# A change to a kernel

A Trainium2 kernel in Tile. Each change is traced through the code before it is run; then its result is given, and at the end why.

## The inputs

From the reference program:

~~~python
kernel_name = 'mk_sandwich_d1_jaxref_r4_b2c2d7'
_drawn_inputs = setup_inputs
def setup_inputs(seed: int=0):
    np.random.seed(seed)
    _w = jnp.asarray
    def _L0_attn_setup():
        import jax, jax.numpy as jnp
        import numpy as np
        import math
        B, T, D = (4, 1024, 512)
        H = 16
        HD = D // H
        L = 64
        K_TOP = 4
        key = jax.random.key(seed)
        ks = jax.random.split(key, 10)
        lim = 1.0 / math.sqrt(D)
        u = lambda k, shape: jax.random.uniform(k, shape, jnp.float32, -lim, lim)
        return {'hidden_states': jax.random.normal(ks[0], (B, T, D), jnp.float32), 'Wq': u(ks[1], (D, D)), 'bq': u(ks[2], (D,)), 'Wk': u(ks[3], (D, D)), 'bk': u(ks[4], (D,)), 'Wv': u(ks[5], (D, D)), 'bv': u(ks[6], (D,)), 'Wo': u(ks[7], (D, D)), 'bo': u(ks[8], (D,)), 'latent_keys': jax.random.normal(ks[9], (L, D), jnp.float32) * 0.1}
    _L0_attn_in = _L0_attn_setup()
    def _L0_ffn_setup():
        import jax, jax.numpy as jnp
        import numpy as np
        D_MODEL = 512
        D_EXPERT = 2048
        EPS = 1e-08
        def ternary_quant(w):
            scale = jnp.mean(jnp.abs(w)) + EPS
            q = jnp.clip(jnp.round(w / scale), -1.0, 1.0) * scale
            return w + jax.lax.stop_gradient(q - w)
        key = jax.random.key(seed)
        k_x, k_up, k_gate, k_down = jax.random.split(key, 4)
        std_in = 1.0 / np.sqrt(D_MODEL)
        std_exp = 1.0 / np.sqrt(D_EXPERT)
        return {'x': jax.random.normal(k_x, (4, 512, D_MODEL), dtype=jnp.float32), 'W_up': jax.random.normal(k_up, (D_EXPERT, D_MODEL), dtype=jnp.float32) * std_in, 'W_gate': jax.random.normal(k_gate, (D_EXPERT, D_MODEL), dtype=jnp.float32) * std_in, 'W_down': jax.random.normal(k_down, (D_MODEL, D_EXPERT), dtype=jnp.float32) * std_exp}
    _L0_ffn_in = _L0_ffn_setup()
    _d = {'L0_attn_hidden_states': _L0_attn_in['hidden_states'], 'L0_attn_Wq': _L0_attn_in['Wq'], 'L0_attn_bq': _L0_attn_in['bq'], 'L0_attn_Wk': _L0_attn_in['Wk'], 'L0_attn_bk': _L0_attn_in['bk'], 'L0_attn_Wv': _L0_attn_in['Wv'], 'L0_attn_bv': _L0_attn_in['bv'], 'L0_attn_Wo': _L0_attn_in['Wo'], 'L0_attn_bo': _L0_attn_in['bo'], 'L0_attn_latent_keys': _L0_attn_in['latent_keys'], 'L0_ffn_W_up': _L0_ffn_in['W_up'], 'L0_ffn_W_gate': _L0_ffn_in['W_gate'], 'L0_ffn_W_down': _L0_ffn_in['W_down']}
    _x0 = _d['L0_attn_hidden_states']
    _d['L0_attn_hidden_states'] = jax.random.normal(jax.random.fold_in(jax.random.key(seed), 1), (2, 2048, 512), dtype=_x0.dtype)
    del _x0
    return _d
def setup_inputs(seed=0):
    import zlib
    import numpy as np
    out = dict(_drawn_inputs(seed))
    spreads = {}
    factors = {'L0_attn_bq': 3.303}
    for name, (base, spread) in spreads.items():
        noise = np.random.default_rng([zlib.crc32(name.encode()), seed]).standard_normal(out[name].shape)
        drawn = base * np.exp(spread * noise) if base else spread * noise
        out[name] = jnp.asarray(drawn.astype(out[name].dtype))
    for name, factor in factors.items():
        out[name] = (out[name] * factor).astype(out[name].dtype)
    return out
~~~

## The kernel

This version passes the check below. Lines that stand in the diff are not repeated here, as marked.

~~~python
import math
from contextlib import ExitStack
import concourse.bass as bass
import concourse.tile as tile
from concourse import mybir
from concourse.masks import make_identity
from concourse._compat import with_exitstack
F32 = mybir.dt.float32
F32R = mybir.dt.float32r
AF = mybir.ActivationFunctionType
ALU = mybir.AluOpType
AX = mybir.AxisListType
P = 128
H = 16
HD = 32
L = 64
K_TOP = 4
LN_EPS = 1e-5
QUANT_EPS = 1e-8
MAGIC = 1.5 * 2.0**23
PAD = -3.0e38
TAKEN = -3.2e38
@with_exitstack
def latent_attention_ternary_glu(
    ctx: ExitStack,
    tc: tile.TileContext,
    x_in: bass.AP,
    wqT: bass.AP,
    wvT: bass.AP,
    woT: bass.AP,
    bqv: bass.AP,
    bo: bass.AP,
    latk: bass.AP,
    latv: bass.AP,
    wuT: bass.AP,
    wgT: bass.AP,
    wdT: bass.AP,
    out: bass.AP,
):
    nc = tc.nc
    NT, D = x_in.shape
    E = wuT.shape[1]
    DC = D // P
    EC = E // P
    TB = 512
    TT = TB // P
# ... lines 47 to 70 stand in the diff
    bqv_sb = wpool.tile([P, 2, DC], F32, name="bqv_sb")
    bo_sb = wpool.tile([P, D], F32, name="bo_sb")
    lk = wpool.tile([P, DC, 2 * L], F32, name="lk")
    lv = wpool.tile([P, H // 2, HP], F32, name="lv")
    nc.sync.dma_start(out=wq, in_=wqT.rearrange("(c p) n -> p c n", p=P))
    nc.sync.dma_start(out=lk, in_=latk)
    nc.sync.dma_start(out=bqv_sb, in_=bqv)
    nc.sync.dma_start(out=wv, in_=wvT.rearrange("(c p) n -> p c n", p=P))
# ... lines 79 to 104 stand in the diff
    nc.gpsimd.memset(ones, 1.0)
    minus_half = wpool.tile([P, TT], F32, name="minus_half")
    nc.gpsimd.memset(minus_half, -0.5)
    minus_magic = wpool.tile([P, 1], F32, name="minus_magic")
# ... lines 109 to 124 stand in the diff
        nc.vector.tensor_scalar(sc, total, 1.0 / (P * DC * CH), QUANT_EPS, ALU.mult, ALU.add)
# ... lines 126 to 196 stand in the diff
                    nc.tensor.matmul(
                        pls[pr][:, t * P : (t + 1) * P],
# ... lines 199 to 370 stand in the diff
    from concourse.bass_utils import run_bass_kernel_spmd
    a = {k.removeprefix("L0_attn_").removeprefix("L0_ffn_"): np.asarray(v) for k, v in inputs.items()}
    x = a["hidden_states"]
    B, T, D = x.shape
    lat = a["latent_keys"].reshape(L, H, HD)
    latk = np.zeros((P, D // P, 2 * L), lat.dtype)
    latv = np.zeros((P, H // 2, 2 * HD), lat.dtype)
    for h in range(H):
        c, j = divmod(h, P // HD)
        i = h % 2
        latk[j * HD : (j + 1) * HD, c, i * L : (i + 1) * L] = lat[:, h, :].T
        latv[i * L : (i + 1) * L, h // 2, i * HD : (i + 1) * HD] = lat[:, h, :]
    arrays = {
        "x": x.reshape(B * T, D),
        "wqT": a["Wq"].T,
        "wvT": a["Wv"].T,
        "woT": a["Wo"].T,
        "bqv": np.stack([a["bq"].reshape(-1, P).T, a["bv"].reshape(-1, P).T], axis=1),
        "bo": a["bo"].reshape(1, D),
        "latk": latk,
        "latv": latv,
        "wuT": a["W_up"].T,
        "wgT": a["W_gate"].T,
        "wdT": a["W_down"].T,
    }
    arrays = {f"in_{k}": np.ascontiguousarray(v) for k, v in arrays.items()}
    nc = bacc.Bacc("TRN2", target_bir_lowering=False, num_devices=1, dynamic_dma_scratch_size=1024)
    args = [
        nc.dram_tensor(k, v.shape, mybir.dt.from_np(v.dtype), kind="ExternalInput").ap()
        for k, v in arrays.items()
    ]
    args.append(nc.dram_tensor("out_x", (B * T, D), F32, kind="ExternalOutput").ap())
    with tile.TileContext(nc) as tc:
        latent_attention_ternary_glu(tc, *args)
    r = run_bass_kernel_spmd(nc, [arrays], core_ids=[0])
    return r.results[0]["out_x"].reshape(B, T, D)
~~~

## The check

Each version is built for the chip and then run in the instruction-level simulator with its race detector on. The run must end, and the outputs must be finite and agree with the reference within bounds. A version can fail by a data race, a semaphore race, a deadlock, NaN or inf, wrong values, a read of memory that it has not written, or a refusal by the build. The simulator fills memory that was never written with NaN and refuses most reads of bytes that still belong to an earlier tile. Tile gives a tile its slot at its first write; tiles of one tag take their slots in the order in which the code first writes them, while other ready work may be reordered; a deadlock over slots is found when the kernel is built.

## Change 1, to the kernel above

~~~diff
--- before.py
+++ after.py
@@ -47,24 +47,30 @@
     NB = NT // TB
     G = 2 * TT
     HP = P // 2
-    LW = L + K_TOP
     wpool = ctx.enter_context(tc.tile_pool(name="weights", bufs=1))
     work = ctx.enter_context(tc.tile_pool(name="work", bufs=2))
     small = ctx.enter_context(tc.tile_pool(name="small", bufs=4))
     ps_at = ctx.enter_context(tc.tile_pool(name="ps_at", bufs=2, space=bass.MemoryType.PSUM))
     ps_up = ctx.enter_context(tc.tile_pool(name="ps_up", bufs=1, space=bass.MemoryType.PSUM))
     ps_acc = ctx.enter_context(tc.tile_pool(name="ps_acc", bufs=TT, space=bass.MemoryType.PSUM))
+    ctx.enter_context(tc.manual_schedule())
     def at_psum(name):
         return ps_at.tile([P, 512], F32, tag="at", name=name)
+    def acc_psum(name):
+        return ps_acc.tile([P, D], F32, tag="acc", name=name)
+    def transposed(tag, name, dtype):
+        return work.tile([P, DC, TB], dtype, tag=tag, name=name, bufs=2)
+    def skip(tag, name):
+        transposed(tag, f"skip_{tag}_{name}", F32)
+    x_tiles = {}
     def load_x(b):
-        tiles = []
+        x_tiles[b] = []
         for t in range(TT):
-            xt = work.tile([P, D], F32, tag="x", name=f"x_{b}_{t}", bufs=8)
+            xt = work.tile([P, D], F32, tag="x", name=f"x_{b}_{t}", bufs=3 * TT)
             r = b * TB + t * P
             nc.sync.dma_start(out=xt, in_=x_in[r : r + P, :])
-            tiles.append(xt)
-        return tiles
-    x_tiles = {0: load_x(0)}
+            x_tiles[b].append(xt)
+    load_x(0)
     wq = wpool.tile([P, DC, D], F32, name="wq")
     wv = wpool.tile([P, DC, D], F32, name="wv")
     wo = wpool.tile([P, DC, D], F32, name="wo")
@@ -79,26 +85,27 @@
     nc.sync.dma_start(out=lv, in_=latv)
     nc.sync.dma_start(out=bo_sb, in_=bo.to_broadcast([P, D]))
     CH = E
+    hT_0 = transposed("X", "hT_0", F32)
+    attnT_0 = transposed("Y", "attnT_0", F32)
     raw = {"u": [], "g": [], "d": []}
-    for c in range(DC):
-        w = wpool.tile([P, CH], F32, tag="chunk", name=f"raw_u_{c}", bufs=3 * DC)
-        nc.sync.dma_start(out=w, in_=wuT[c * P : (c + 1) * P, :])
-        raw["u"].append(w)
-    for c in range(DC):
-        w = wpool.tile([P, CH], F32, tag="chunk", name=f"raw_g_{c}", bufs=3 * DC)
-        nc.sync.dma_start(out=w, in_=wgT[c * P : (c + 1) * P, :])
-        raw["g"].append(w)
+    for n, src in (("u", wuT), ("g", wgT)):
+        for c in range(DC):
+            w = wpool.tile([P, CH], F32, tag="chunk", name=f"raw_{n}_{c}", bufs=3 * DC)
+            nc.sync.dma_start(out=w, in_=src[c * P : (c + 1) * P, :])
+            raw[n].append(w)
     nc.sync.dma_start(out=wo, in_=woT.rearrange("(c p) n -> p c n", p=P))
     for c in range(DC):
         if c < DC - 1:
             w = wpool.tile([P, CH], F32, tag="chunk", name=f"raw_d_{c}", bufs=3 * DC)
         else:
-            w = work.tile([P, CH], F32, tag="hT", name=f"raw_d_{c}", bufs=4)
+            w = work.tile([P, CH], F32, tag="X", name=f"raw_d_{c}", bufs=2)
         nc.sync.dma_start(
             out=w.rearrange("p (c n) -> p c n", n=D),
             in_=wdT[c * E // 4 : (c + 1) * E // 4, :].rearrange("(c p) n -> p c n", p=P),
         )
         raw["d"].append(w)
+    junk = work.tile([P, CH], F32, tag="Y", name="junk", bufs=2)
+    load_x(1)
     ident = wpool.tile([P, P], F32, name="ident")
     make_identity(nc, ident)
     ones = wpool.tile([P, P], F32, name="ones")
@@ -109,16 +116,13 @@
     nc.gpsimd.memset(minus_magic, -MAGIC)
     tern = {"u": [], "g": [], "d": []}
     scales = {}
-    def ternary(n):
-        chunks = raw[n]
-        part = small.tile([P, DC], F32, tag="wpart", name=f"part_{n}")
-        for c, w in enumerate(chunks):
-            nc.vector.tensor_reduce(
-                part[:, c : c + 1], w, AX.X, ALU.add, apply_absolute_value=True
-            )
-            yield
+    inverses = {}
+    sums = {n: wpool.tile([P, DC], F32, name=f"sums_{n}") for n in raw}
+    def sum_abs(n, c):
+        nc.scalar.activation(junk, raw[n][c], AF.Abs, accum_out=sums[n][:, c : c + 1])
+    def scale(n):
         tot = at_psum(f"tot_{n}")
-        nc.tensor.matmul(tot[:, :DC], lhsT=ones, rhs=part, start=True, stop=True)
+        nc.tensor.matmul(tot[:, :DC], lhsT=ones, rhs=sums[n], start=True, stop=True)
         total = small.tile([P, 1], F32, tag="wtotal", name=f"total_{n}")
         nc.vector.tensor_reduce(total, tot[:, :DC], AX.X, ALU.add)
         sc = wpool.tile([P, 1], F32, name=f"scale_{n}")
@@ -126,71 +130,83 @@
         scales[n] = sc
         inv = wpool.tile([P, 1], F32, name=f"inv_{n}")
         nc.vector.reciprocal(inv, sc)
-        for c, w in enumerate(chunks):
-            nc.vector.tensor_scalar(w, w, inv, MAGIC, ALU.mult, ALU.add)
-            q = wpool.tile([P, CH], F32R, tag="chunk", name=f"tern_{n}_{c}", bufs=3 * DC)
-            nc.scalar.activation(q, w, AF.Sign, bias=minus_magic)
-            tern[n].append(q)
-            yield
-    def ln_stats(srcs, name, scale=None):
-        n = len(srcs)
-        mv = small.tile([P, n, 2], F32, tag="mv", name=f"mv_{name}")
-        for i, s in enumerate(srcs):
-            st = small.tile([P, 6], F32, tag="st", name=f"st_{name}_{i}")
-            nc.vector.bn_stats(st, s)
-            nc.vector.bn_aggr(mv[:, i, :], st)
-        rs = small.tile([P, n], F32, tag="rs", name=f"rs_{name}")
-        square = 1.0 if scale is None else scale[1]
-        nc.gpsimd.tensor_scalar(rs, mv[:, :, 1], square, LN_EPS, ALU.mult, ALU.add)
-        nc.gpsimd.tensor_tensor(rs, rs, minus_half[:, :n], ALU.pow)
-        if scale is not None:
-            nc.gpsimd.tensor_scalar(rs, rs, scale[0], 0.0, ALU.mult, ALU.add)
-        return mv, rs
-    def ln_apply(dst, src, mv, rs, i):
-        nc.vector.tensor_scalar(
-            dst, src, mv[:, i, 0:1], rs[:, i : i + 1], ALU.subtract, ALU.mult
-        )
-    def ln_transposed(srcs, name, split):
-        mv, rs = ln_stats(srcs, name)
-        hT = work.tile([P, DC, TB], F32R if split else F32, tag="hT", name=f"hT_{name}", bufs=4)
-        lT = work.tile([P, DC, TB], F32R, tag="hT", name=f"lT_{name}", bufs=4) if split else None
-        for t in range(TT):
-            h = work.tile([P, D], F32, tag="row", name=f"h_{name}_{t}", bufs=3)
-            ln_apply(h, srcs[t], mv, rs, t)
-            pt = at_psum(f"pt_{name}_{t}")
-            for c in range(DC):
-                nc.tensor.transpose(pt[:, c * P : (c + 1) * P], h[:, c * P : (c + 1) * P], ident)
-            dst = hT[:, :, t * P : (t + 1) * P]
-            src = pt.rearrange("p (c k) -> p c k", k=P)
-            if split:
+        inverses[n] = inv
+    def rounded(n, c, engine):
+        w = raw[n][c]
+        engine.tensor_scalar(w, w, inverses[n], MAGIC, ALU.mult, ALU.add)
+    def sign(n, c):
+        q = wpool.tile([P, CH], F32R, tag="chunk", name=f"tern_{n}_{c}", bufs=3 * DC)
+        nc.scalar.activation(q, raw[n][c], AF.Sign, bias=minus_magic)
+        tern[n].append(q)
+    class Norm:
+        def __init__(self, name):
+            self.name = name
+            self.mv = small.tile([P, TT, 2], F32, tag="mv", name=f"mv_{name}")
+            self.rs = small.tile([P, TT], F32, tag="rs", name=f"rs_{name}")
+        def stats(self, t, src):
+            st = small.tile([P, 6], F32, tag="st", name=f"st_{self.name}_{t}")
+            nc.vector.bn_stats(st, src)
+            nc.vector.bn_aggr(self.mv[:, t, :], st)
+        def rstd(self, lo, hi, scale=None):
+            rs = self.rs[:, lo:hi]
+            square = 1.0 if scale is None else scale[1]
+            nc.gpsimd.tensor_scalar(rs, self.mv[:, lo:hi, 1], square, LN_EPS, ALU.mult, ALU.add)
+            nc.gpsimd.tensor_tensor(rs, rs, minus_half[:, : hi - lo], ALU.pow)
+            if scale is not None:
+                nc.gpsimd.tensor_scalar(rs, rs, scale[0], 0.0, ALU.mult, ALU.add)
+        def apply(self, dst, src, t):
+            nc.vector.tensor_scalar(
+                dst, src, self.mv[:, t, 0:1], self.rs[:, t : t + 1], ALU.subtract, ALU.mult
+            )
+    def row(name):
+        return work.tile([P, D], F32, tag="row", name=name, bufs=4)
+    def transpose_row(h, name):
+        pt = at_psum(f"pt_{name}")
+        for c in range(DC):
+            nc.tensor.transpose(pt[:, c * P : (c + 1) * P], h[:, c * P : (c + 1) * P], ident)
+        return pt.rearrange("p (c k) -> p c k", k=P)
+    class Attention:
+        def __init__(self, b, hT=None, attnT=None):
+            self.b = b
+            self.x = x_tiles[b]
+            self.hT = hT
+            self.attnT = attnT
+            self.norm_a = Norm(f"a{b}")
+            self.norm_o = Norm(f"o{b}")
+            self.norm_f = Norm(f"f{b}")
+            self.rows = {}
+            self.qT, self.w, self.top, self.m8, self.left, self.wT, self.pv = ({} for _ in range(7))
+            self.po = {}
+        def a_stats(self, t):
+            self.norm_a.stats(t, self.x[t])
+        def a_rstd(self, lo, hi):
+            self.norm_a.rstd(lo, hi)
+        def a_apply(self, t):
+            self.rows["a", t] = row(f"h_a{self.b}_{t}")
+            self.norm_a.apply(self.rows["a", t], self.x[t], t)
+        def a_trans(self, t, engine=None):
+            if self.hT is None:
+                self.hT = transposed("X", f"hT_{self.b}", F32)
+                skip("X", self.b)
+            src = transpose_row(self.rows.pop(("a", t)), f"a{self.b}_{t}")
+            dst = self.hT[:, :, t * P : (t + 1) * P]
+            if engine is nc.vector:
+                nc.vector.tensor_copy(dst, src)
+            else:
                 nc.scalar.copy(dst, src)
-                nc.vector.tensor_tensor(
-                    lT[:, :, t * P : (t + 1) * P], src, dst.bitcast(F32), ALU.subtract
-                )
-            elif t % 2 == 0:
-                nc.scalar.copy(dst, src)
-            else:
-                nc.vector.tensor_copy(dst, src)
-            if t % 2 == 1:
-                yield
-        return (hT, lT) if split else hT
-    h2T = {}
-    def attention(b):
-        x = x_tiles[b]
-        hT = yield from ln_transposed(x, f"a{b}", False)
-        attnT = work.tile([P, DC, TB], F32, tag="hT", name=f"attnT_{b}", bufs=4)
-        def logits(c):
-            nm = f"{b}_{c}"
+        def q(self, c):
+            nm = f"{self.b}_{c}"
             pq = at_psum(f"pq_{nm}")
             for k in range(DC):
                 nc.tensor.matmul(
-                    pq, lhsT=wq[:, k, c * P : (c + 1) * P], rhs=hT[:, k, :],
+                    pq, lhsT=wq[:, k, c * P : (c + 1) * P], rhs=self.hT[:, k, :],
                     start=(k == 0), stop=(k == DC - 1),
                 )
-            qT = work.tile([P, TB], F32, tag="qT", name=f"qT_{nm}", bufs=2)
-            nc.scalar.activation(qT, pq, AF.Identity, bias=bqv_sb[:, 0, c : c + 1])
-            ws = []
-            pls = [at_psum(f"pl_{nm}_{pr}") for pr in range(2)]
+            self.qT[c] = work.tile([P, TB], F32, tag="qT", name=f"qT_{nm}", bufs=1)
+            nc.scalar.activation(self.qT[c], pq, AF.Identity, bias=bqv_sb[:, 0, c : c + 1])
+        def l(self, c):
+            qT = self.qT.pop(c)
+            pls = [at_psum(f"pl_{self.b}_{c}_{pr}") for pr in range(2)]
             for t in range(TT):
                 for pr in range(2):
                     rows = slice(pr * HP, (pr + 1) * HP)
@@ -199,172 +215,382 @@
                         lhsT=qT[rows, t * P : (t + 1) * P], rhs=lk[rows, c, :],
                         start=True, stop=True, tile_position=(pr * HP, 0),
                     )
-            for hf, pl in enumerate(pls):
-                w = work.tile([P, G, LW], F32, tag="w", name=f"w_{nm}_{hf}", bufs=2)
-                left = work.tile([P, G, LW], F32, tag="left", name=f"left_{nm}_{hf}", bufs=1)
-                m8 = small.tile([P, G, 8], F32, tag="m8", name=f"m8_{nm}_{hf}")
-                ri = small.tile([P, G], F32, tag="ri", name=f"ri_{nm}_{hf}")
-                nc.gpsimd.memset(w[:, :, L:LW], PAD)
+            for pr in range(2):
+                i = 2 * c + pr
+                self.w[i] = work.tile([P, G, L], F32, tag="w", name=f"w_{self.b}_{i}", bufs=4)
                 nc.scalar.activation(
-                    w[:, :, 0:L], pl.rearrange("p (g l) -> p g l", l=L), AF.Copy,
+                    self.w[i], pls[pr].rearrange("p (g l) -> p g l", l=L), AF.Copy,
                     scale=1.0 / math.sqrt(HD),
                 )
-                for g in range(G):
-                    nc.vector.max(m8[:, g, :], w[:, g, 0:L])
-                nc.vector.memset(m8[:, :, K_TOP:8], PAD)
-                for g in range(G):
-                    nc.vector.match_replace(left[:, g, :], m8[:, g, :], w[:, g, :], TAKEN)
-                top = m8[:, :, 0:1]
-                nc.vector.tensor_tensor(
-                    w[:, :, 0:L], w[:, :, 0:L], top.to_broadcast([P, G, L]), ALU.subtract
-                )
-                nc.vector.tensor_tensor(
-                    w[:, :, L:LW], m8[:, :, 0:K_TOP], top.to_broadcast([P, G, K_TOP]),
-                    ALU.subtract,
-                )
-                nc.scalar.activation(w, w, AF.Exp)
-                nc.vector.tensor_reduce(ri, w[:, :, L:LW], AX.X, ALU.add)
-                nc.vector.reciprocal(ri, ri)
-                nc.vector.scalar_tensor_tensor(
-                    w[:, :, 0:L], left[:, :, 0:L], TAKEN, w[:, :, 0:L], ALU.is_equal, ALU.mult
-                )
-                pk = work.tile([P, G, L], F32, tag="pk", name=f"pk_{nm}_{hf}", bufs=4)
-                nc.vector.tensor_tensor(
-                    pk, w[:, :, 0:L],
-                    ri.rearrange("p (g o) -> p g o", o=1).to_broadcast([P, G, L]), ALU.mult,
-                )
-                ws.append(pk)
-            return ws
-        def values(c, ws):
-            nm = f"{b}_{c}"
-            wT = work.tile([P, 2, TB], F32, tag="wT", name=f"wT_{nm}", bufs=1)
+        def m(self, i):
+            m8 = small.tile([P, G, 8], F32, tag="m8", name=f"m8_{self.b}_{i}")
+            self.m8[i] = m8
+            for g in range(G):
+                nc.vector.max(m8[:, g, :], self.w[i][:, g, :])
+            nc.vector.memset(m8[:, :, K_TOP:8], PAD)
+        def r(self, i):
+            w, m8 = self.w[i], self.m8.pop(i)
+            left = work.tile([P, G, L], F32, tag="left", name=f"left_{self.b}_{i}", bufs=1)
+            self.left[i] = left
+            for g in range(G):
+                nc.vector.match_replace(left[:, g, :], m8[:, g, :], w[:, g, :], TAKEN)
+            best = m8[:, :, 0:1]
+            nc.vector.tensor_tensor(w, w, best.to_broadcast([P, G, L]), ALU.subtract)
+            self.top[i] = small.tile([P, G, K_TOP], F32, tag="top", name=f"top_{self.b}_{i}")
+            nc.vector.tensor_tensor(
+                self.top[i], m8[:, :, 0:K_TOP], best.to_broadcast([P, G, K_TOP]), ALU.subtract
+            )
+        def e(self, i):
+            nc.scalar.activation(self.top[i], self.top[i], AF.Exp)
+            nc.scalar.activation(self.w[i], self.w[i], AF.Exp)
+        def n(self, i):
+            w = self.w[i]
+            ri = small.tile([P, G], F32, tag="ri", name=f"ri_{self.b}_{i}")
+            nc.vector.tensor_reduce(ri, self.top.pop(i), AX.X, ALU.add)
+            nc.vector.reciprocal(ri, ri)
+            nc.vector.scalar_tensor_tensor(
+                w, self.left.pop(i), TAKEN, w, ALU.is_equal, ALU.mult
+            )
+            nc.vector.tensor_tensor(
+                w, w, ri.rearrange("p (g o) -> p g o", o=1).to_broadcast([P, G, L]), ALU.mult
+            )
+        def t(self, c):
+            nm = f"{self.b}_{c}"
+            self.wT[c] = work.tile([P, 2, TB], F32, tag="wT", name=f"wT_{nm}", bufs=1)
             for pr in range(2):
+                w = self.w.pop(2 * c + pr)
                 pw = at_psum(f"pw_{nm}_{pr}")
                 for t in range(TT):
                     nc.tensor.transpose(
-                        pw[:, t * P : (t + 1) * P], ws[pr][:, 2 * t : 2 * t + 2, :], ident
+                        pw[:, t * P : (t + 1) * P], w[:, 2 * t : 2 * t + 2, :], ident
                     )
-                if pr == 0:
-                    nc.scalar.copy(wT[:, pr, :], pw)
-                else:
-                    nc.vector.tensor_copy(wT[:, pr, :], pw)
-            pv = at_psum(f"pv_{nm}")
+                nc.scalar.copy(self.wT[c][:, pr, :], pw)
+        def v(self, c):
+            if self.attnT is None:
+                self.attnT = transposed("Y", f"attnT_{self.b}", F32)
+                skip("Y", self.b)
+            self.pv[c] = at_psum(f"pv_{self.b}_{c}")
             for k in range(DC):
                 nc.tensor.matmul(
-                    pv, lhsT=wv[:, k, c * P : (c + 1) * P], rhs=hT[:, k, :],
+                    self.pv[c], lhsT=wv[:, k, c * P : (c + 1) * P], rhs=self.hT[:, k, :],
                     start=(k == 0), stop=False,
                 )
+        def y(self, c):
+            pv, wT = self.pv.pop(c), self.wT.pop(c)
             for pr in range(2):
                 nc.tensor.matmul(
                     pv[pr * HP : (pr + 1) * HP, :], lhsT=lv[:, 2 * c + pr, :], rhs=wT[:, pr, :],
                     start=False, stop=True, tile_position=(0, pr * HP),
                 )
-            nc.vector.tensor_scalar(
-                attnT[:, c, :], pv, bqv_sb[:, 1, c : c + 1], None, ALU.add
+            nc.scalar.activation(
+                self.attnT[:, c, :], pv, AF.Identity, bias=bqv_sb[:, 1, c : c + 1]
             )
-        ws = {0: logits(0)}
-        yield
-        for c in range(1, DC):
-            ws[c] = logits(c)
-            yield
-            values(c - 1, ws.pop(c - 1))
-            yield
-        yield
-        values(DC - 1, ws.pop(DC - 1))
-        yield
-        for hf in range(TT // 2):
-            os = []
-            for t in (2 * hf, 2 * hf + 1):
-                po = at_psum(f"po_{b}_{t}")
-                for c in range(DC):
+        def o(self, t, chunks=range(DC), psum=at_psum):
+            if t not in self.po:
+                self.po[t] = psum(f"po_{self.b}_{t}")
+            for c in chunks:
+                nc.tensor.matmul(
+                    self.po[t], lhsT=self.attnT[:, c, t * P : (t + 1) * P], rhs=wo[:, c, :],
+                    start=(c == 0), stop=(c == DC - 1),
+                )
+        def o_bias(self, t):
+            o = self.rows["o", t] = row(f"o_{self.b}_{t}")
+            nc.vector.tensor_tensor(o, self.po.pop(t), bo_sb, ALU.add)
+            self.norm_o.stats(t, o)
+        def o_rstd(self, lo, hi):
+            self.norm_o.rstd(lo, hi)
+        def o_apply(self, t, engine=nc.gpsimd):
+            o = self.rows.pop(("o", t))
+            self.norm_o.apply(o, o, t)
+            engine.tensor_tensor(self.x[t], self.x[t], o, ALU.add)
+        def f_stats(self, t):
+            self.norm_f.stats(t, self.x[t])
+        def f_rstd(self, lo, hi):
+            self.norm_f.rstd(lo, hi)
+        def f_apply(self, t):
+            self.rows["f", t] = row(f"h_f{self.b}_{t}")
+            self.norm_f.apply(self.rows["f", t], self.x[t], t)
+        def f_alloc(self):
+            self.hi = transposed("X", f"hT_f{self.b}", F32R)
+            self.lo = transposed("Y", f"lT_f{self.b}", F32R)
+        def f_trans(self, t):
+            src = transpose_row(self.rows.pop(("f", t)), f"f{self.b}_{t}")
+            dst = self.hi[:, :, t * P : (t + 1) * P]
+            nc.scalar.copy(dst, src)
+            nc.vector.tensor_tensor(
+                self.lo[:, :, t * P : (t + 1) * P], src, dst.bitcast(F32), ALU.subtract
+            )
+    class Experts:
+        def __init__(self, b, parts):
+            self.b = b
+            self.parts = parts
+            self.pu, self.pg, self.h, self.hid = {}, {}, {}, {}
+            self.norm = Norm(f"y{b}")
+        def up(self, n, e):
+            p = ps_up.tile([P, TB], F32, tag=n, name=f"p{n}_{self.b}_{e}")
+            for k in range(DC):
+                for i, part in enumerate(self.parts):
                     nc.tensor.matmul(
-                        po, lhsT=attnT[:, c, t * P : (t + 1) * P], rhs=wo[:, c, :],
-                        start=(c == 0), stop=(c == DC - 1),
+                        p, lhsT=tern[n][k][:, e * P : (e + 1) * P], rhs=part[:, k, :],
+                        start=(k == 0 and i == 0), stop=(k == DC - 1 and i == 1),
                     )
-                o = work.tile([P, D], F32, tag="row", name=f"o_{b}_{t}", bufs=3)
-                nc.vector.tensor_tensor(o, po, bo_sb, ALU.add)
-                os.append(o)
-            mv, rs = ln_stats(os, f"o{b}_{hf}")
-            for i, o in enumerate(os):
-                ln_apply(o, o, mv, rs, i)
-                xt = x[2 * hf + i]
-                nc.gpsimd.tensor_tensor(xt, xt, o, ALU.add)
-            yield
-        h2T[b] = yield from ln_transposed(x, f"f{b}", True)
-    def feed_forward(b, others):
-        parts = h2T.pop(b)
-        acc = [
-            ps_acc.tile([P, D], F32, tag="acc", name=f"acc_{b}_{t}") for t in range(TT)
-        ]
-        def down(e, hid):
+            (self.pu if n == "u" else self.pg)[e] = p
+        def tanh(self, e):
+            self.h[e] = work.tile([P, TB], F32, tag="hid", name=f"h_{self.b}_{e}", bufs=2)
+            nc.scalar.activation(self.h[e], self.pu[e], AF.Tanh, scale=half_u[0])
+        def silu(self, e):
+            nc.vector.scalar_tensor_tensor(
+                self.h[e], self.h[e], 1.0, self.pu.pop(e), ALU.add, ALU.mult
+            )
+        def gate(self, e):
+            nc.vector.tensor_tensor(self.h[e], self.h[e], self.pg.pop(e), ALU.mult)
+        def high(self, e):
+            hi = work.tile([P, TB], F32R, tag="hid_hi", name=f"hi_{self.b}_{e}", bufs=2)
+            nc.scalar.copy(hi, self.h[e])
+            self.hid[e] = [hi]
+        def low(self, e):
+            lo = work.tile([P, TB], F32R, tag="hid_lo", name=f"lo_{self.b}_{e}", bufs=2)
+            nc.vector.tensor_tensor(lo, self.h.pop(e), self.hid[e][0].bitcast(F32), ALU.subtract)
+            self.hid[e].append(lo)
+        def down(self, e):
+            if e == 0:
+                self.acc = [acc_psum(f"acc_{self.b}_{t}") for t in range(TT)]
             wd = tern["d"][e // DC][:, (e % DC) * D : (e % DC + 1) * D]
+            hid = self.hid.pop(e)
             for t in range(TT):
                 for i, part in enumerate(hid):
                     nc.tensor.matmul(
-                        acc[t], lhsT=part[:, t * P : (t + 1) * P], rhs=wd,
+                        self.acc[t], lhsT=part[:, t * P : (t + 1) * P], rhs=wd,
                         start=(e == 0 and i == 0), stop=(e == EC - 1 and i == 1),
                     )
-        before = None
-        for e in range(EC):
-            pu = ps_up.tile([P, TB], F32, tag="up", name=f"pu_{b}_{e}")
-            pg = ps_up.tile([P, TB], F32, tag="gate", name=f"pg_{b}_{e}")
-            for n, p in (("u", pu), ("g", pg)):
-                for k in range(DC):
-                    for i, part in enumerate(parts):
-                        nc.tensor.matmul(
-                            p, lhsT=tern[n][k][:, e * P : (e + 1) * P], rhs=part[:, k, :],
-                            start=(k == 0 and i == 0), stop=(k == DC - 1 and i == 1),
-                        )
-            h = work.tile([P, TB], F32, tag="hid", name=f"h_{b}_{e}", bufs=2)
-            hi = work.tile([P, TB], F32R, tag="hid_hi", name=f"hi_{b}_{e}", bufs=2)
-            lo = work.tile([P, TB], F32R, tag="hid_lo", name=f"lo_{b}_{e}", bufs=2)
-            nc.scalar.activation(h, pu, AF.Tanh, scale=half_u[0])
-            nc.vector.scalar_tensor_tensor(h, h, 1.0, pu, ALU.add, ALU.mult)
-            nc.vector.tensor_tensor(h, h, pg, ALU.mult)
-            nc.scalar.copy(hi, h)
-            nc.vector.tensor_tensor(lo, h, hi.bitcast(F32), ALU.subtract)
-            if before is not None:
-                down(*before)
-            before = (e, (hi, lo))
-            next(others, None)
-        down(*before)
-        x = x_tiles.pop(b)
-        mv, rs = ln_stats(acc, f"y{b}", out_scale)
-        for t in range(TT):
-            y = work.tile([P, D], F32, tag="row", name=f"y_{b}_{t}", bufs=3)
-            ln_apply(y, acc[t], mv, rs, t)
-            nc.gpsimd.tensor_tensor(x[t], x[t], y, ALU.add)
-            r = b * TB + t * P
-            nc.sync.dma_start(out=out[r : r + P, :], in_=x[t])
+        def y_stats(self, t):
+            self.norm.stats(t, self.acc[t])
+        def y_rstd(self, lo, hi):
+            self.norm.rstd(lo, hi, out_scale)
+        def y_out(self, t, engine=nc.gpsimd):
+            x = x_tiles[self.b][t]
+            y = row(f"y_{self.b}_{t}")
+            self.norm.apply(y, self.acc[t], t)
+            engine.tensor_tensor(x, x, y, ALU.add)
+            r = self.b * TB + t * P
+            nc.sync.dma_start(out=out[r : r + P, :], in_=x)
     half_u = []
     out_scale = []
-    def prepare():
-        yield from ternary("u")
-        half = wpool.tile([P, 1], F32, name="half_u")
-        nc.vector.tensor_scalar_mul(half, scales["u"], 0.5)
-        half_u.append(half)
-        yield from ternary("g")
-        yield from ternary("d")
-        first = wpool.tile([P, 1], F32, name="out_scale")
-        square = wpool.tile([P, 1], F32, name="out_square")
-        nc.vector.tensor_scalar(first, half, scales["g"], scales["d"], ALU.mult, ALU.mult)
-        nc.vector.tensor_tensor(square, first, first, ALU.mult)
-        out_scale.extend((first, square))
-    prep = prepare()
-    for _ in attention(0):
-        for _ in range(2):
-            next(prep, None)
-    for _ in prep:
-        pass
+    A = Attention(0, hT_0, attnT_0)
+    for t in range(TT):
+        A.a_stats(t)
+        if t % 2:
+            A.a_rstd(t - 1, t + 1)
+    for t in range(TT):
+        A.a_apply(t)
+        A.a_trans(t, nc.vector if t % 2 else nc.scalar)
+    A.q(0)
+    sum_abs("u", 0)
+    A.l(0)
+    sum_abs("u", 1)
+    A.q(1)
+    A.m(0)
+    A.r(0)
+    A.e(0)
+    sum_abs("u", 2)
+    sum_abs("u", 3)
+    for i in range(8):
+        c = i // 2
+        if i < 7:
+            A.m(i + 1)
+        A.n(i)
+        if i < 7:
+            A.r(i + 1)
+            A.e(i + 1)
+        if i % 2 == 0:
+            if c < DC - 1:
+                A.l(c + 1)
+        else:
+            A.t(c)
+            if c + 2 < DC:
+                A.q(c + 2)
+            A.v(c)
+            A.y(c)
+            for t in range(TT):
+                A.o(t, [c], acc_psum)
+        if i == 0:
+            scale("u")
+            half = wpool.tile([P, 1], F32, name="half_u")
+            nc.vector.tensor_scalar_mul(half, scales["u"], 0.5)
+            half_u.append(half)
+            for k in range(DC):
+                rounded("u", k, nc.gpsimd)
+        elif i == 1:
+            sum_abs("g", 0)
+            sum_abs("g", 1)
+        elif i == 2:
+            sign("u", 0)
+            sum_abs("g", 2)
+        elif i == 3:
+            sum_abs("g", 3)
+            sign("u", 1)
+            scale("g")
+            for k in range(DC):
+                rounded("g", k, nc.gpsimd)
+        elif i == 4:
+            sign("u", 2)
+            sign("u", 3)
+        elif i == 5:
+            sign("g", 0)
+            sign("g", 1)
+        elif i == 6:
+            sign("g", 2)
+            sum_abs("d", 0)
+        else:
+            sign("g", 3)
+            sum_abs("d", 1)
+            sum_abs("d", 2)
+            sum_abs("d", 3)
+    nxt = Attention(1)
+    A.o_bias(0)
+    A.o_bias(1)
+    A.o_rstd(0, 2)
+    A.o_bias(2)
+    A.o_bias(3)
+    A.o_rstd(2, 4)
+    for t in range(TT):
+        nxt.a_stats(t)
+    nxt.a_rstd(0, 4)
+    for t in range(TT):
+        A.o_apply(t, nc.vector if t % 2 else nc.gpsimd)
+    for t in range(TT):
+        A.f_stats(t)
+        if t % 2:
+            A.f_rstd(t - 1, t + 1)
+    A.f_alloc()
+    for t in range(TT):
+        A.f_apply(t)
+    for t in range(TT):
+        A.f_trans(t)
+    scale("d")
+    first = wpool.tile([P, 1], F32, name="out_scale")
+    square = wpool.tile([P, 1], F32, name="out_square")
+    nc.vector.tensor_scalar(first, half, scales["g"], scales["d"], ALU.mult, ALU.mult)
+    nc.vector.tensor_tensor(square, first, first, ALU.mult)
+    out_scale.extend((first, square))
+    for k in range(DC):
+        rounded("d", k, nc.gpsimd)
+    def pieces(A, after):
+        at = {(e, k): [] for e in range(EC) for k in range(4)}
+        def put(e, k, f, *args):
+            at[e, k].append(lambda: f(*args))
+        put(0, 0, A.a_apply, 0)
+        put(0, 0, A.a_apply, 1)
+        put(0, 1, A.a_trans, 0)
+        put(0, 1, A.a_trans, 1)
+        put(0, 1, A.a_apply, 2)
+        put(0, 1, A.a_apply, 3)
+        put(0, 2, A.a_trans, 2)
+        put(0, 2, A.a_trans, 3)
+        put(1, 0, A.q, 0)
+        put(1, 1, A.l, 0)
+        put(2, 0, A.q, 1)
+        put(2, 2, A.l, 1)
+        put(3, 0, A.q, 2)
+        put(4, 0, A.q, 3)
+        put(5, 1, A.l, 2)
+        put(7, 1, A.l, 3)
+        for i in range(8):
+            put(2 + i, 0, A.m, i)
+            put(2 + i, 2, A.r, i)
+            put(3 + i, 3, A.e, i)
+            put(3 + i, 1, A.n, i)
+        for c in range(DC):
+            put(4 + 2 * c, 2, A.t, c)
+            put(5 + 2 * c, 0, A.v, c)
+            put(5 + 2 * c, 0, A.y, c)
+        put(11, 1, A.o, 0)
+        put(11, 2, A.o, 1)
+        put(11, 2, A.o_bias, 0)
+        put(12, 0, A.o, 2)
+        put(12, 0, A.o_bias, 1)
+        put(12, 0, A.o_rstd, 0, 2)
+        put(12, 1, A.o, 3)
+        put(12, 1, A.o_bias, 2)
+        put(12, 2, A.o_apply, 0)
+        put(12, 2, A.o_apply, 1)
+        put(12, 2, A.o_bias, 3)
+        put(12, 2, A.o_rstd, 2, 4)
+        put(13, 0, A.o_apply, 2)
+        put(13, 0, A.o_apply, 3)
+        put(13, 1, A.f_stats, 0)
+        put(13, 1, A.f_stats, 1)
+        put(13, 1, A.f_rstd, 0, 2)
+        put(13, 2, A.f_stats, 2)
+        put(13, 2, A.f_stats, 3)
+        put(13, 2, A.f_rstd, 2, 4)
+        put(14, 0, A.f_apply, 0)
+        put(14, 0, A.f_apply, 1)
+        put(14, 1, A.f_alloc)
+        put(14, 1, A.f_trans, 0)
+        put(14, 1, A.f_trans, 1)
+        put(14, 1, A.f_apply, 2)
+        put(14, 1, A.f_apply, 3)
+        put(15, 0, A.f_trans, 2)
+        put(15, 0, A.f_trans, 3)
+        if after is not None:
+            put(14, 2, after.a_stats, 0)
+            put(14, 2, after.a_stats, 1)
+            put(15, 1, after.a_stats, 2)
+            put(15, 1, after.a_stats, 3)
+            put(15, 1, after.a_rstd, 0, 4)
+        return at
+    prev = None
     for b in range(NB):
-        if b + 1 < NB:
-            x_tiles[b + 1] = load_x(b + 1)
-            others = attention(b + 1)
-        else:
-            others = iter(())
-        feed_forward(b, others)
-        for _ in others:
-            pass
+        if b > 0:
+            A, nxt = nxt, after
+        after = None
+        F = Experts(b, (A.hi, A.lo))
+        at = {}
+        for e in range(EC):
+            if e == 4 and b + 2 < NB:
+                load_x(b + 2)
+            if e == 4:
+                after = Attention(b + 2) if b + 2 < NB else None
+                if b + 1 < NB:
+                    later = pieces(nxt, after)
+                    at.update({k: v for k, v in later.items() if k[0] >= 4})
+            elif e == 0 and b + 1 < NB:
+                at.update({k: v for k, v in pieces(nxt, None).items() if k[0] < 4})
+            def do(k):
+                for f in at.get((e, k), ()):
+                    f()
+            F.up("u", e)
+            do(3)
+            F.tanh(e)
+            do(0)
+            F.silu(e)
+            F.up("g", e)
+            do(1)
+            F.gate(e)
+            F.high(e)
+            if e > 0:
+                F.down(e - 1)
+            elif prev is not None:
+                prev.down(EC - 1)
+            if b == 0 and e < 4:
+                sign("d", e)
+            do(2)
+            if e == 0 and prev is not None:
+                for t in range(TT):
+                    prev.y_stats(t)
+                prev.y_rstd(0, TT)
+            if e == 1 and prev is not None:
+                for t in range(TT):
+                    prev.y_out(t)
+            F.low(e)
+        prev = F
+    prev.down(EC - 1)
+    for t in range(TT):
+        prev.y_stats(t)
+        prev.y_rstd(t, t + 1)
+    for t in range(TT):
+        prev.y_out(t, nc.vector if t % 2 else nc.gpsimd)
 def kernel(**inputs):
     import numpy as np
     import concourse.bacc as bacc
~~~

### Trace

1. The diff in its order.
   - It drops `LW`, adds `manual_schedule()` and new helpers, and gives the `x` tag `3 * TT` slots.
   - Tag `hT` (4 slots) becomes `X` and `Y` (2 each). `raw_d_3` goes in `X` and `junk` in `Y`; `load_x(1)` is added.
   - Absolute sums move from VectorE `tensor_reduce` to ScalarE `Abs` with `accum_out`. Rounding moves to GpSimd.
   - `Norm`, `Attention` and `Experts` replace the generators. `qT` goes from 2 slots to 1, `w` from 2 to 4 and `row` from 3 to 4; `pk` is gone and `top` is new.
   - The attention output of block 0 uses the `acc` banks.
   - `pieces` places the work of block b+1 by (e, k) in the feed-forward loop. Output of block b is deferred to the loop of b+1.

2. Sizes: D=512, E=2048, NT=4096, so DC=4, EC=16, TT=4, NB=8. PSUM: `at` 2 banks, `u` and `g` 1 each, `acc` 4, together 8. The tag names `u`/`g` replace `up`/`gate` with the same count, so PSUM fits.

3. Operands. Does any GpSimd instruction touch PSUM? `rounded` uses `raw` and `inverses` in SBUF, `rstd` uses `mv`/`rs`, and `o_apply` and `y_out` add SBUF rows. None does. `silu` reads `h` (SBUF) and `pu` (PSUM); `gate` reads `h` and `pg`; `f_trans` subtracts an SBUF tile from one PSUM source. Each has one PSUM input, as the Trainium skill's PSUM page requires of VectorE.

4. Values in the softmax. `m` takes the top 8, then sets columns 4..7 to `PAD`. `r` marks the top four `TAKEN` in `left`. `w` and `top` both lose the maximum and both pass `Exp`. `n` sums `top`, masks by `left == TAKEN` and scales. The same mathematics without the pad columns; no `w[:, :, L:LW]` is read any more. `sums[n]` gets all 4 columns before `scale(n)`: u by i=0, g by i=3, d by i=7. This closes.

5. Tag `w`, 4 slots, in `pieces`: `l(0)` at (1,1) and `l(1)` at (2,2) fill four. `l(2)` at (5,1) follows `t(0)` at (4,2), and `l(3)` at (7,1) follows `t(1)` at (6,2). No wait points forward here.

6. Tag `row`, 4 slots: block 0 holds `o` 0..3, then `f` 0..3 after the `o_apply` calls. In the loop `o_bias` 3 comes after `o_apply` 0 and 1, and `f_apply` 2, 3 come after `f_trans` 0, 1. This closes.

7. Tag `acc`: at e=1 `F.down(0)` first writes banks that `prev.y_out` reads later in the text. Is this a cycle? `y_out` runs on VectorE/GpSimd and depends on `prev.down(15)` and `y_stats` from e=0, not on `F.down(0)`. TensorE waits and VectorE goes on. No cycle.

8. Tag `chunk`, 12 slots: `raw` takes 11, `tern_u_0` the twelfth, `tern_u_1` the slot of `raw_u_0` after `sign("u", 0)`. `tern_d_3` is first write 23 and needs `raw_d_2`, whose last reader is `sign("d", 2)`. This closes.

9. Tag `X`, 2 slots. First writes: `raw_d_3` by DMA and `hT_0`, then `hT_f0` once `hT_0` has had its last `v`. `hT_f0` is read by `F.up` until e=15 of block 0. Next is `hT_1`, in `a_trans` 0 at (0,1) of block 0, since `at.update(...)` at e=0 brings in pieces with `k[0] < 4`. Which slot is free? `raw_d_3` is rounded before the loop, but its last reader is `sign("d", e)` with e=3. So the `nc.scalar.copy(dst, src)` into `hT_1` stands on ScalarE at e=0 and waits for a ScalarE `Sign` at e=3. With instructions kept in written order, as `manual_schedule()` says by its name, the copy waits for an instruction behind it on its own queue; the skill calls ScalarE's queue strict FIFO. The `skip` tile is never written and comes after `hT_1`, so it cannot supply this slot.

10. Could a scheduler that still moves ready work escape step 9? `sign("d", 3)` depends only on rounding and `chunk` slots, so it could be moved ahead. The result rests on the order being kept.

11. Tag `qT`, now `bufs=1`, in `pieces`. `q(0)` (1,0), `l(0)` (1,1), `q(1)` (2,0), `l(1)` (2,2), `q(2)` (3,0), `q(3)` (4,0), `l(2)` (5,1). `qT_3` is first written by ScalarE at (4,0), yet `qT_2` is read by the matmuls of `l(2)` at (5,1). Does TensorE reach `l(2)`? `pq_3` keeps one `at` bank while its ScalarE reader waits. At (4,2) `t(0)` fills the other bank with `pw_0_0`, and its copy to `wT` stands on ScalarE behind the blocked `qT_3` write. `pw_0_1` then finds no bank, so TensorE stops before `l(2)`. A second cycle in written order, between ScalarE and TensorE.

12. Tag `Y`: `junk` ends at `sum_abs("d", 3)` before the loop, `lT_f0` takes `attnT_0`'s slot, and `attnT_1` at (5,0) takes `junk`'s. No cycle.

13. Tag `x`, 12 slots for three blocks: `load_x(2)` at e=4 of block 0 is the third set. `load_x(3)` at e=4 of block 1 reuses block 0's, whose `y_out` was placed at e=1. This closes.

14. Space: the `x` tag grows by 4 tiles of 2 KiB, while `w`, `pk` and `qT` together shrink by more (`pk` alone gives back 8 KiB). Growth is small.

15. Forecast. Values, operands and most tags close. Besides the one on `acc` in step 7, two slot waits point forward: `hT_1` on `raw_d_3` at e=0 of block 0, met first, and `qT_3` on `l(2)` at e=4. Both are cycles on every schedule that keeps the written order, and slot cycles are found at the build. The remaining doubt is whether `manual_schedule()` keeps that order. A deadlock is expected.

Verdict before the run: it deadlocks (chance of passing: 14 in 100).

### Result

The version deadlocked.

~~~text
DeadlockException: Deadlock detected!
Tile hT_1_823 (needed by I-830, InstTensorCopy from kernel.py::196) is waiting for a slot of tag 'X' of pool 'work' (bufs=2); all of that tag's slots are held by hT_f0_742, raw_d_3_121.
Tile pt_a1_2_846 (needed by I-847, InstMatmult from kernel.py::166) is waiting for a slot of tag 'at' of pool 'ps_at' (bufs=2); all of that tag's slots are held by pt_a1_0_825, pt_a1_1_831.
If the tiles on a line above must be live at the same time, raise bufs= for their tag or give some of them another tag.
  line 629, in kernel: with tile.TileContext(nc) as tc:
~~~

## Trying a fix

Step 9 found it: `hT_1_823` finds both `X` slots held, by `hT_f0_742` and by `raw_d_3_121`, whose last `Sign` stood at e=3. The line for `pt_a1_2_846` follows from the stalled copies. Step 11's `qT_3` cycle is a second fault of the same kind and is mended too.

~~~diff
--- before.py
+++ after.py
@@ -476,4 +476,5 @@
     for k in range(DC):
         rounded("d", k, nc.gpsimd)
+        sign("d", k)
     def pieces(A, after):
         at = {(e, k): [] for e in range(EC) for k in range(4)}
@@ -493,5 +494,5 @@
         put(2, 2, A.l, 1)
         put(3, 0, A.q, 2)
-        put(4, 0, A.q, 3)
+        put(6, 0, A.q, 3)
         put(5, 1, A.l, 2)
         put(7, 1, A.l, 3)
@@ -574,6 +575,4 @@
             elif prev is not None:
                 prev.down(EC - 1)
-            if b == 0 and e < 4:
-                sign("d", e)
             do(2)
             if e == 0 and prev is not None:
~~~

All four `sign("d", k)` now precede the loop, so `raw_d_3` is free before `hT_1`; their `chunk` slots come from earlier signs. `q(3)` at (6,0) follows `l(2)` at (5,1) and precedes `l(3)` at (7,1), so one `qT` slot suffices. No tile grows, which matters because SBUF is nearly full. The remaining forward wait, on `acc` at e=1, leaves VectorE free to run `y_out`. Values never yet checked are the main risk. Chance of passing: 84 in 100.

The patched version passed the check.

The pass bears out that written order matters for tag `X`: with `sign("d", k)` before the loop, the build completes and the values agree. The patch cures the fault; it was not run on a chip. It gives up the spread of those `Sign` calls over e=0 to 3, alongside the feed-forward work, and puts `q(3)` two steps later. The `qT` hunk was not tested alone, so step 11's cycle is not proven by a run.

## Why change 1 failed

The rule, from code and message: a slot's last use must not have to wait for the first write that needs the slot. It does where it is written behind that write on one in-order engine, as here, or where a chain of waits over other engines leads back to it, as in step 11. That `manual_schedule()` keeps the written order is likely, from its name and this result.

Before the change, tag `hT` had four slots, and `prepare()` ran to its end, with every weight `Sign`, ahead of `feed_forward`. For `qT`, `logits(c)` wrote and read the tile in one call, with two slots.

On a chip. The build stops while the instructions are being ordered, so no program exists and nothing reaches a chip.

The trace in hindsight. The forecast was right. Step 9 decided it, with both holders of tag `X` as printed. The result settles the doubt of step 10: the `Sign` was not moved ahead.

Step 14 is false: "`w`, `pk` and `qT` together shrink by more". Before, they took 4352 + 8192 + 4096 = 16640 bytes per partition; after, 8192 + 0 + 2048 = 10240. They shrink by 6400, less than the 8192 that `x` adds, and `row` adds 2048. The patched version keeps these sizes and still fits.

Step 11's second cycle, on `qT`, was never seen in a run; the patched version removes it by order, with `bufs=1` kept. In step 12, which `Y` slot `lT_f0` takes is a guess, harmless since both are free by then. Steps 9 and 11 rest on the meaning of `manual_schedule()`.

To carry over. When a change fixes the instruction order by hand, and above all where a one-off tile shares a rotating tag, find for each first write the last use, read or write, of the slot it needs. Check that this use does not stand behind the write on one engine, and that no chain of waits over other engines makes it wait for the write.
